# A change to a kernel

A Trainium2 kernel in Tile for eight cores. Each change is traced through the code before it is run; then its result is given, and at the end why.

## The inputs

From the reference program:

~~~python
kernel_name = 'mk_adj_preln_d4_adj_128_7f21da'
~~~

The reference program's inputs, by name, type and shape, before any split over the cores:

~~~text
x: bfloat16 [2708, 128]
adj: bfloat16 [2708, 2708]
L0_gnn_weight: bfloat16 [128, 128]
L0_gnn_att_src: bfloat16 [1, 128]
L0_gnn_att_dst: bfloat16 [1, 128]
L1_gnn_weight: bfloat16 [128, 128]
L2_gnn_W_n: bfloat16 [128, 128]
L2_gnn_b_n: bfloat16 [128]
L2_gnn_W_c: bfloat16 [128, 128]
L2_gnn_b_c: bfloat16 [128]
L2_gnn_gamma: bfloat16 [128]
L2_gnn_beta: bfloat16 [128]
L3_gnn_W: bfloat16 [128, 128]
L3_gnn_a: bfloat16 [1, 256]
~~~

## The kernel

This version passes the check below.

~~~python
import contextlib
import concourse.bass as bass
import concourse.tile as tile
from concourse import mybir
from concourse.masks import make_identity
N = 2708
F = 128
KT = 22
LT = KT - 1
MN = 128 * LT
MW = MN // 8
W = MW + 4
CH = (0, 112, 212)
RC = ((0, 126), (126, 126), (252, 88))
G = [list(range(8))]
BF = mybir.dt.bfloat16
FP = mybir.dt.float32
ACT = mybir.ActivationFunctionType
OP = mybir.AluOpType
def input_shard_spec():
    return {}
def kernel(tc: tile.TileContext, ins: dict, outs: list) -> None:
    nc = tc.nc
    out = outs[0]
    adj = ins["adj"]
    nc.scalar.preload_act_table_set("natural_log_exp_and_others")
    pid = nc.sync.partition_id()
    off = nc.s_assert_within(nc.sync.snap(pid * MW), 0, MN - MW)
    toff = nc.s_assert_within(nc.sync.snap(MN + 4 * pid - (pid // 5) * 20), MN, N - 4)
    pidv = nc.gpsimd.partition_id()
    with contextlib.ExitStack() as es:
        es.enter_context(nc.allow_low_precision("bf16 operands"))
        es.enter_context(tc.manual_schedule(engines={
            mybir.EngineType.PE, mybir.EngineType.Activation, mybir.EngineType.DVE, mybir.EngineType.SP}))
        sb = es.enter_context(tc.sbuf_pool(name="sb", bufs=1))
        wk = es.enter_context(tc.sbuf_pool(name="wk", bufs=2))
        ps = es.enter_context(tc.psum_pool(name="ps", bufs=1))
        def acc(dt=FP, shape=(128, W)):
            return ps.tile(list(shape), dt, name="acc", tag="acc", bufs=4)
        def feat(dt=FP, shape=(128, 2, 130)):
            return ps.tile(list(shape), dt, name="feat", tag="feat", bufs=2)
        def one(tag, dt=FP, shape=(128, W)):
            return ps.tile(list(shape), dt, name=tag, tag=tag, bufs=1)
        E0f = sb.tile([128, KT, 68], FP, name="E0")
        nc.gpsimd.memset(E0f[:, LT, :], 0.0)
        first = contextlib.ExitStack()
        cc0 = first.enter_context(tc.collective(replica_groups=G, shared_outs=[E0f[:]], sems=3))
        mm = nc.tensor.matmul
        act = nc.scalar.activation
        ve = nc.vector
        ident = sb.tile([128, 128], BF, name="ident")
        make_identity(nc, ident[:])
        ones = sb.tile([128, W], BF, name="ones")
        ve.memset(ones[:], 1.0)
        onesF = sb.tile([128, 128], BF, name="onesF")
        ve.memset(onesF[:], 1.0 / F)
        onesF32 = sb.tile([128, 1], FP, name="onesF32")
        ve.memset(onesF32[:], 1.0 / F)
        eps = sb.tile([128, 1], FP, name="eps")
        ve.memset(eps[:], 1e-5)
        tiny = sb.tile([128, 1], FP, name="tiny")
        ve.memset(tiny[:], 2.0 ** -62)
        degb = sb.tile([128, 1], FP, name="degb")
        ve.memset(degb[:], 1.0 + 1e-8)
        An = sb.tile([128, KT, W], BF, name="An")
        ve.memset(An[:, LT, :], 0.0)
        cen = sb.tile([128, 128], BF, name="cen")
        ve.tensor_sub(cen[:], ident[:], onesF[:])
        identF = sb.tile([128, 128], FP, name="identF")
        ve.tensor_copy(identF[:], ident[:])
        xn = sb.tile([85, 4, F], BF, name="xn")
        att = sb.tile([2, F], BF, name="att")
        vec = sb.tile([4, F], BF, name="vec")
        wt = {}
        def wload(eng, k):
            wt[k] = sb.tile([F, F], BF, name="w_" + k)
            eng.dma_start(out=wt[k][:], in_=ins[k][:, :])
        wload(nc.scalar, "L0_gnn_weight")
        for i, k in enumerate(["L0_gnn_att_src", "L0_gnn_att_dst"]):
            nc.scalar.dma_start(out=att[i:i + 1, :], in_=ins[k][:, :])
        nc.sync.dma_start(out=xn[0:84, :, :], in_=ins["x"][bass.ds(off, MW), :].rearrange("(p c) f -> p c f", c=4))
        nc.sync.dma_start(out=xn[84:85, :, :], in_=ins["x"][bass.ds(toff, 4), :].rearrange("(p c) f -> p c f", c=4))
        nc.gpsimd.dma_start(out=vec[0:2, :], in_=ins["L3_gnn_a"][:, :].rearrange("o (a f) -> (o a) f", a=2))
        for i, k in enumerate(["L2_gnn_gamma", "L2_gnn_beta"]):
            nc.gpsimd.dma_start(out=vec[2 + i:3 + i, :], in_=ins[k][:].rearrange("(o f) -> o f", o=1))
        mcol, tcol = bass.ds(off, MW), bass.ds(toff, 4)
        def an_load(t):
            nc.sync.dma_start(out=An[:, t:t + 7, 0:MW],
                              in_=adj[0:MN, mcol].rearrange("(p t) c -> p t c", t=LT)[:, t:t + 7, :])
        an_load(0)
        nc.sync.dma_start(out=An[:, 0:LT, MW:W], in_=adj[0:MN, tcol].rearrange("(p t) c -> p t c", t=LT))
        an_load(7)
        nc.sync.dma_start(out=An[0:N - MN, LT, 0:MW], in_=adj[MN:N, mcol])
        nc.sync.dma_start(out=An[0:N - MN, LT, MW:W], in_=adj[MN:N, tcol])
        brow = sb.tile([128, F], BF, name="brow")
        nc.gpsimd.memset(brow[:], 0.0)
        for i, k in enumerate(["L2_gnn_b_n", "L2_gnn_b_c"]):
            nc.gpsimd.dma_start(out=brow[i:i + 1, :], in_=ins[k][:].rearrange("(o f) -> o f", o=1))
        for k in ["L1_gnn_weight", "L2_gnn_W_n", "L2_gnn_W_c", "L3_gnn_W"]:
            wload(nc.gpsimd, k)
        fm = sb.tile([128, 8], FP, name="fm")
        nc.gpsimd.memset(fm[:], 1.0)
        nc.gpsimd.memset(fm[:, 5:8], 0.0)
        f0 = sb.tile([128, 1], FP, name="f0")
        nc.gpsimd.tensor_copy(f0[:], fm[:, bass.ds(pidv, 1)])
        Eb = []
        for i in range(2):
            t = sb.tile([128, KT, F], BF, name=f"E{i + 1}")
            nc.gpsimd.memset(t[:, LT, :], 0.0)
            Eb.append(t)
        Ug = sb.tile([128, KT, 3], FP, name="Ug")
        nc.gpsimd.memset(Ug[:, LT, :], 0.0)
        XW = sb.tile([128, KT, F], BF, name="XW")
        nc.gpsimd.memset(XW[:, LT, :], 0.0)
        S0f = sb.tile([128, 3, 68], FP, name="S0")
        nc.gpsimd.memset(S0f[:, :, 64], 0.0)
        def nat(t):
            return t[:, 0:MW].rearrange("f (t q) -> f q t", q=16)
        def tq(t):
            return t[:, 0:MW].rearrange("f (q t) -> f t q", t=LT)
        def split(t):
            return t[:, 0:MW].rearrange("f (t q) -> f t q", q=16)
        def mmv(p, w, src, view, start=True, stop=True):
            if view is None:
                mm(p[:], w, src[:], start=start, stop=stop)
            else:
                mm(p[:, 0:MW], w, view(src), start=start, stop=False)
                mm(p[:, MW:W], w, src[:, MW:W], start=False, stop=stop)
        def warm(n):
            if n:
                p = one("wm")
                for _ in range(n):
                    mm(p[:], ones[:, 0:128], ones[:], start=True, stop=True)
        def centre(parts, p=None, stop=True):
            first = p is None
            p = p or (acc(), acc())
            for i, (x, view) in enumerate(parts):
                for q in p:
                    mmv(q, cen[:], x, view, start=(first and i == 0), stop=(stop and i == len(parts) - 1))
            return p
        def norm_front(p, wx, n, name, fill=0, mid=None):
            sq = wk.tile([128, W], BF, name="sq")
            act(sq[:], p[0][:], ACT.Square)
            hr = sb.tile([128, W], BF, name="hr" + name)
            ve.tensor_scalar(hr[:], p[1][:], 0.0, None, OP.max)
            warm(fill)
            pv = one("yp", FP, (128, 4))
            for c, a in enumerate(CH):
                mm(pv[:, c:c + 1], sq[:, a:a + 128], onesF[:, 0:1], start=True, stop=True)
            hp = [feat(FP, (128, 1, 130)), feat(FP, (128, 2, 130))]
            for c, a in enumerate(CH):
                mm(hp[c > 0][:, max(c - 1, 0), 0:n], hr[:, a:a + 128], wx, start=True, stop=True)
            pr = acc()
            mm(pr[:], onesF[:], sq[:], start=True, stop=True)
            if mid:
                mid()
            lv3 = wk.tile([128, 3], FP, name="lv3")
            act(lv3[:], pv[:, 0:3], ACT.Ln, bias=eps[:])
            rs3 = wk.tile([128, 3], FP, name="rs3")
            act(rs3[:], lv3[:], ACT.Exp, scale=-0.5)
            return hr, hp, rs3, pr
        def row_scale(pr, s=slice(0, W), dst=None, lv=None):
            if lv is None:
                lv = wk.tile([128, W], FP, name="lv")
                act(lv[:, s], pr[:, s], ACT.Ln, bias=eps[:])
            rs = dst if dst is not None else wk.tile([128, W], FP, name="rs")
            act(rs[:, s], lv[:, s], ACT.Exp, scale=-0.5)
            return rs
        def scaled(dst, hp, s3):
            nc.scalar.mul(dst[:, 0, 0:F], hp[0][:, 0, 0:F], s3[:, 0:1])
            ve.tensor_mul(dst[:, 1:3, 0:F], hp[1][:, :, 0:F], s3[:, 1:3].unsqueeze(2).to_broadcast([128, 2, F]))
        def send_chunk(cc, sem, dst, src, c):
            a = (0, 0, 12)[c]
            inc = cc.remote_dma_broadcast_einops(
                dst[:, 7 * c:7 * c + 7, :], src[a:a + 112, c, :], remote_sem=sem,
                repeat="R (t q) f -> S (R q) t f", sizes={"q": 16})
            if c == 2:
                inc += cc.remote_dma_broadcast_einops(
                    dst[0:32, LT, :], src[124:128, 2, :], remote_sem=sem, repeat="R p f -> S (R p) f")
            return inc
        def landed(cc, sem, dst, c, inc):
            cc.wait_inc(sem, inc, acquire=[dst[:, 7 * c:(7 * c + 7 if c < 2 else KT), :]])
        def send_all(cc, src, E):
            incs = [send_chunk(cc, cc.sems[c], E, src, c) for c in range(3)]
            for c in range(3):
                landed(cc, cc.sems[c], E, c, incs[c])
        def gather_nodes(src, E):
            with tc.collective(replica_groups=G, shared_outs=[E[:]], sems=3) as cc:
                send_all(cc, src, E)
            return E
        def transposed(k, p, i):
            nc.tensor.transpose(p[:, i, :], wt[k][:], ident[:])
        def replicated(col, name):
            t = sb.tile([F, 128], BF, name=name)
            nc.scalar.mul(t[:], ones[:, 0:128], col)
            return t
        warm(7)
        pw0 = one("yp", BF, (128, 1, 128))
        transposed("L0_gnn_weight", pw0, 0)
        W0T = sb.tile([F, F], BF, name="W0T")
        nc.scalar.copy(W0T[:], pw0[:, 0, :])
        warm(3)
        paT = feat(BF, (128, 4))
        nc.tensor.transpose(paT[:, 0:2], att[:], ident[0:2, 0:2])
        aT = sb.tile([128, 2], BF, name="aT")
        ve.tensor_copy(aT[:], paT[:, 0:2])
        warm(1)
        pw = feat(FP, (128, 2))
        mm(pw[:], wt["L0_gnn_weight"][:], aT[:], start=True, stop=True)
        wsd = sb.tile([F, 2], BF, name="wsd")
        ve.tensor_copy(wsd[:], pw[:])
        wd0 = sb.tile([F, 1], FP, name="wd0")
        ve.tensor_copy(wd0[:], pw[:, 1:2])
        wd0r = replicated(wd0[:], "wd0r")
        warm(2)
        pt = acc(BF, (128, 4, 86))
        for c in range(4):
            nc.tensor.transpose(pt[:, c, 0:85], xn[:, c, :], ident[0:85, 0:85])
        xb = sb.tile([128, W], BF, name="xb0")
        xbv = xb[:].rearrange("f (p c) -> f c p", c=4)
        nc.scalar.copy(xbv[:, 0:2, :], pt[:, 0:2, 0:85])
        ve.tensor_copy(xbv[:, 2:4, :], pt[:, 2:4, 0:85])
        warm(1)
        p1 = centre([(xb, tq)])
        x0 = sb.tile([128, W], FP, name="x0")
        hr0, hp0, rs0, pr0 = norm_front(p1, W0T[:], F, "0", fill=2)
        pa = one("wm", FP, (128, 4))
        for c, a in enumerate(CH):
            mm(pa[:, c:c + 1], hr0[:, a:a + 128], wsd[:, 0:1], start=True, stop=True)
        pd = acc()
        mm(pd[:], wd0r[:], hr0[:], start=True, stop=True)
        S0 = S0f[:].bitcast(BF)
        ve.tensor_mul(S0f[:, :, 66], pa[:, 0:3], rs0[:])
        u3 = wk.tile([128, 3], FP, name="u3")
        act(u3[:], S0f[:, :, 66], ACT.Exp)
        us3 = wk.tile([128, 3], FP, name="us3")
        ve.tensor_scalar(S0f[:, :, 67], S0f[:, :, 66], -0.8, None, OP.mult)
        ve.tensor_mul(us3[:], u3[:], rs0[:])
        act(S0f[:, :, 65], S0f[:, :, 66], ACT.Exp, scale=-0.8)
        scaled(S0, hp0, us3)
        nc.scalar.copy(S0[:, :, F], u3[:])
        send_all(cc0, S0f, E0f)
        first.close()
        E0 = E0f[:].bitcast(BF)
        gate = S0[:, 2, 0:2]
        nc.gpsimd.tensor_scalar(An[:, 14, 0:2], gate, 0.0, None, OP.mult)
        Ar = []
        for c, (r0, n) in enumerate(RC):
            t = sb.tile([n, KT * 128], BF, name=f"Ar{c}")
            nc.gpsimd.memset(t[:, N:], 0.0)
            nc.gpsimd.tensor_scalar(t[:, 0:2], gate[0:n], 0.0, None, OP.mult)
            Ar.append(t)
        def ar_load(c):
            r0, n = RC[c]
            m = min(n, MW - r0)
            nc.sync.dma_start(out=Ar[c][0:m, 0:N], in_=adj[bass.ds(off + r0, m), :])
            if m < n:
                nc.sync.dma_start(out=Ar[c][m:n, 0:N], in_=adj[bass.ds(toff, 4), :])
        ar_load(0)
        an_load(14)
        ar_load(1)
        ar_load(2)
        rs = row_scale(pr0)
        dl = wk.tile([128, W], FP, name="z")
        ve.tensor_mul(tq(dl), split(pd), split(rs))
        ve.tensor_mul(dl[:, MW:W], pd[:, MW:W], rs[:, MW:W])
        WT = sb.tile([F, 3, F], BF, name="WT")
        WnT, WcT, W3T = WT[:, 0, :], WT[:, 1, :], WT[:, 2, :]
        warm(2)
        pwT = acc(BF, (128, 3, 128))
        for i, k in enumerate(["L2_gnn_W_n", "L2_gnn_W_c", "L3_gnn_W"]):
            transposed(k, pwT, i)
        pvT = one("yp", BF, (128, 4))
        nc.tensor.transpose(pvT[:], vec[:], ident[0:4, 0:4])
        warm(8)
        p0 = sb.tile([128, W], BF, name="p0")
        act(p0[:], dl[:], ACT.Exp, scale=0.8)
        vT = sb.tile([128, 4], BF, name="vT")
        nc.scalar.copy(vT[:], pvT[:])
        vTf = sb.tile([128, 4], FP, name="vTf")
        nc.scalar.copy(vTf[:], pvT[:])
        nc.scalar.copy(WT[:], pwT[:])
        p1 = centre([(xb, tq)], stop=False)
        zn, zd = acc(), acc()
        AT = sb.tile([128, KT, W], BF, name="AT")
        dcol = sb.tile([128, 3], FP, name="dcol")
        ve.memset(dcol[:], 0.0)
        junkA = wk.tile([128, KT, 512], BF, name="D", bufs=2).rearrange("p t c -> p (t c)")[:, 0:N]
        def flip(c, t0, m, pool=feat):
            n = RC[c][1]
            p = pool(BF, (128, m, n))
            for i in range(m):
                t = t0 + i
                nc.tensor.transpose(p[:, i, :], Ar[c][:, t:MN:LT] if t < LT else Ar[c][:, MN:], ident[0:n, 0:n])
            return c, t0, m, p
        def flipped(cp, c, t0, m, p):
            r0, n = RC[c]
            k = min(n, MW - r0)
            cp(AT[:, t0:t0 + m, 0:MW].rearrange("p m (t q) -> p m q t", q=16)[:, :, r0 // LT:(r0 + k) // LT, :],
               p[:, :, 0:k].rearrange("p m (q t) -> p m q t", t=LT))
            if k < n:
                cp(AT[:, t0:t0 + m, MW:W], p[:, :, k:n])
        tbs = {}
        def numer(g):
            for t in range(2):
                mm(zn[:], E0[:, g + t, 0:F], tbs[g][:, t, :], start=(g + t == 0), stop=(g + t == KT - 1))
        AC = (2,)
        def capped(g, eng):
            d = wk.tile([128, 2, W], BF, name="d0", bufs=4)
            for t in range(2):
                if eng is ve:
                    ve.tensor_scalar(d[:, t, :], p0[:], E0f[:, g + t, 65:66], None, OP.max)
                else:
                    r = wk.tile([128, W], FP, name="lv")
                    act(r[:], dl[:], ACT.Relu, bias=E0f[:, g + t, 66:67])
                    act(d[:, t, :], r[:], ACT.Exp, scale=0.8, bias=E0f[:, g + t, 67:68])
            return d
        def degree(c):
            n = RC[c][1]
            act(junkA[0:n, :], Ar[c][:, 0:N], ACT.Copy, accum_out=dcol[0:n, c:c + 1])
        ds, tas = {0: capped(0, ve)}, {}
        ds[2 * AC[0]] = capped(2 * AC[0], nc.scalar)
        zn, zd = acc(), acc()
        pw3 = one("yp", FP, (128, 2))
        mm(pw3[:], W3T, vT[:, 0:2], start=True, stop=True)
        w3c = sb.tile([F, 2], FP, name="w3c")
        nc.scalar.copy(w3c[:], pw3[:])
        W3x = sb.tile([F, F + 2], BF, name="W3x")
        nc.gpsimd.tensor_copy(W3x[:, 0:F], wt["L3_gnn_W"][:])
        nc.scalar.copy(W3x[:, F:F + 2], w3c[:])
        nc.gpsimd.tensor_copy(x0[:], xb[:])
        degree(0)
        def square(g):
            tbs[g] = wk.tile([128, 2, W], BF, name="tb", bufs=5)
            eng = nc.gpsimd if g // 2 in (0, 1, 3, 5, 6, 8) else ve
            eng.tensor_mul(tbs[g][:], An[:, g:g + 2, :], tas[g][:])
        for i, g in enumerate(range(0, KT, 2)):
            if g + 2 < KT and g + 2 not in ds:
                ds[g + 2] = capped(g + 2, ve)
            tas[g] = ta = wk.tile([128, 2, W], BF, name="ta", bufs=4)
            ve.tensor_mul(ta[:], An[:, g:g + 2, :], ds[g][:])
            if i in (0, 1, 3, 5, 6, 8):
                square(g)
            if i - 1 in (2, 4, 7, 9):
                square(g - 2)
            for t in range(2):
                mm(zd[:], E0[:, g + t, F:F + 1].to_broadcast([128, 128]), ta[:, t, :],
                   start=(g + t == 0), stop=(g + t == KT - 1))
            if i >= 2:
                numer(g - 4)
            if i == 4:
                flipped(nc.scalar.copy, *flip(0, 0, 8))
                degree(1)
                degree(2)
        square(KT - 2)
        fl = flip(0, 16, 6)
        flipped(ve.tensor_copy, *fl)
        numer(KT - 4)
        numer(KT - 2)
        lz = wk.tile([128, W], FP, name="lv")
        act(lz[:], zd[:], ACT.Ln)
        rz = wk.tile([128, W], FP, name="rs")
        act(rz[:], lz[:], ACT.Exp, scale=-1.0)
        dg = one("wm")
        for c, (r0, n) in enumerate(RC):
            k = min(n, MW - r0)
            o = dg[:, 0:MW].rearrange("p (t q) -> p q t", q=16)[:, r0 // LT:(r0 + k) // LT, :]
            lhs_ = dcol[0:n, c:c + 1].to_broadcast([n, 128])
            mm(o, lhs_, identF[0:n, 0:k], start=(c == 0), stop=False)
            if k < n:
                mm(dg[:, MW:W], lhs_, identF[0:n, k:n], start=False, stop=True)
        ld = wk.tile([128, W], FP, name="lv")
        act(ld[:], dg[:], ACT.Ln, bias=degb[:])
        z = wk.tile([128, W], BF, name="zb")
        ve.tensor_mul(z[:], zn[:], rz[:])
        dis = sb.tile([128, W], FP, name="dis")
        act(dis[:], ld[:], ACT.Exp, scale=-0.5)
        W1 = wt["L1_gnn_weight"]
        centre([(z, tq)], p1)
        d3 = sb.tile([128, 3], FP, name="d3")
        def mid1():
            p = acc(FP, (128, 4))
            for c, a in enumerate(CH):
                mm(p[:, c:c + 1], dis[:, a:a + 128], onesF32[:], start=True, stop=True)
            ve.tensor_copy(d3[:], p[:, 0:3])
        hr1, hp1, rs1, pr1 = norm_front(p1, W1[:], F, "1", fill=0, mid=mid1)
        fl = [flip(1, 0, 8, acc), flip(2, 0, 11, acc)]
        s1 = wk.tile([128, 3], FP, name="us3")
        ve.tensor_mul(s1[:], rs1[:], d3[:])
        S1 = wk.tile([128, 3, F], BF, name="S")
        scaled(S1, hp1, s1)
        E1 = gather_nodes(S1, Eb[0])
        lv = wk.tile([128, W], FP, name="lv")
        act(lv[:], pr1[:], ACT.Ln, bias=eps[:])
        fl += [flip(0, 8, 8), flip(1, 8, 8), flip(2, 11, 11, lambda dt, sh: one("yp", dt, sh)), flip(1, 16, 6)]
        for i, f in enumerate(fl):
            flipped(ve.tensor_copy if i in (1, 2, 4) else nc.scalar.copy, *f)
        rs = row_scale(pr1, lv=lv)
        wcr = replicated(w3c[:, 0:1], "wcr")
        wrr = replicated(w3c[:, 1:2], "wrr")
        rd = wk.tile([128, W], FP, name="z")
        ve.tensor_mul(rd[:], rs[:], dis[:])
        g1 = sb.tile([128, W], BF, name="g1")
        ve.tensor_mul(g1[:], hr1[:], rd[:])
        x1 = sb.tile([128, W], FP, name="x1")
        ve.tensor_add(split(x1), tq(z), tq(x0))
        ve.tensor_add(x1[:, MW:W], z[:, MW:W], x0[:, MW:W])
        x1b = sb.tile([128, W], BF, name="x1b")
        ve.tensor_copy(x1b[:], x1[:])
        dz = wk.tile([128, W], FP, name="dz")
        ve.tensor_scalar(dz[:], dg[:], 0.0, None, OP.is_equal)
        dz2 = sb.tile([128, W], FP, name="dz2")
        ve.tensor_add(dz2[:], dz[:], dg[:])
        dzb = sb.tile([128, W], BF, name="dzb")
        nc.gpsimd.tensor_copy(dzb[:], dz2[:])
        a1 = acc()
        for t in range(KT):
            mm(a1[:], E1[:, t, 0:F], AT[:, t, :], start=(t == 0), stop=(t == KT - 1))
            if t == 18:
                mm(a1[:], W1[:], g1[:], start=False, stop=False)
        p1 = centre([(x1b, None)], stop=False)
        y1 = wk.tile([128, W], BF, name="zb")
        ve.scalar_tensor_tensor(y1[:], a1[:], 0.0, dis[:], OP.max, OP.mult)
        warm(2)
        centre([(y1, None)], p1)
        hr2, hp2, rs2, pr2 = norm_front(p1, WnT, F, "2", fill=2)
        S2 = wk.tile([128, 3, F], BF, name="S")
        scaled(S2, hp2, rs2)
        E2 = gather_nodes(S2, Eb[1])
        rs = row_scale(pr2)
        rd2 = wk.tile([128, W], FP, name="z")
        ve.tensor_mul(rd2[:], rs[:], dz2[:])
        h2 = sb.tile([128, W], BF, name="h2")
        ve.tensor_mul(h2[:], hr2[:], rd2[:])
        x2 = sb.tile([128, W], FP, name="x2")
        ve.tensor_add(x2[:], y1[:], x1[:])
        x2b = sb.tile([128, W], BF, name="x2b")
        ve.tensor_copy(x2b[:], x2[:])
        idg = sb.tile([128, W], FP, name="idg")
        ve.reciprocal(idg[:, 0:MW].rearrange("f (q t) -> f q t", t=LT), nat(dz2))
        ve.reciprocal(idg[:, MW:W], dz2[:, MW:W])
        ve.tensor_scalar(idg[:, MW:W], idg[:, MW:W], f0[:], None, OP.mult)
        warm(8)
        a2 = acc()
        mmv(a2, brow[:], dzb, nat, start=True, stop=False)
        for t in range(KT):
            mm(a2[:], E2[:, t, 0:F], An[:, t, :], start=False, stop=(t == KT - 1))
            if t == 6:
                mmv(a2, WcT, h2, nat, start=False, stop=False)
        p1 = centre([(x2b, None)], stop=False)
        pre = sb.tile([128, W], FP, name="pre")
        st = wk.tile([128, 2], FP, name="st")
        ve.scalar_tensor_tensor(pre[:], a2[:], 1.0, idg[:], OP.mult, OP.mult, accum_out=st[:, 0:1])
        junk = wk.tile([128, W], FP, name="z")
        act(junk[:], pre[:], ACT.Square, scale=float(N) ** 0.5, accum_out=st[:, 1:2])
        warm(18)
        es2 = sb.tile([128, 8, 2], FP, name="es2")
        with tc.collective(replica_groups=G, shared_outs=[es2[:]], sems=1) as cc:
            inc = cc.remote_dma_broadcast_einops(es2[:], st[:], remote_sem=cc.sems[0], repeat="R p f -> S p R f")
            cc.wait_inc(cc.sems[0], inc, acquire=[es2[:]])
        tot = wk.tile([128, 2], FP, name="tot")
        ve.tensor_reduce(tot[:], es2[:].rearrange("p r s -> p s r"), mybir.AxisListType.X, OP.add)
        nvar = wk.tile([128, 1], FP, name="nvar")
        ve.scalar_tensor_tensor(nvar[:], tot[:, 0:1], tot[:, 0:1], tot[:, 1:2], OP.mult, OP.subtract)
        mu = wk.tile([128, 1], FP, name="mu")
        ve.tensor_scalar(mu[:], tot[:, 0:1], 1.0 / N, None, OP.mult)
        lb = wk.tile([128, 1], FP, name="lb")
        act(lb[:], nvar[:], ACT.Ln, bias=eps[:], scale=-1.0 / (float(N) * N))
        rb = wk.tile([128, 1], FP, name="rb")
        act(rb[:], lb[:], ACT.Exp, scale=-0.5)
        pm = wk.tile([128, W], FP, name="z")
        ve.tensor_scalar(pm[:], pre[:], mu[:], vTf[:, 2:3], OP.subtract, OP.mult)
        y2 = wk.tile([128, W], BF, name="zb")
        act(y2[:], pm[:], ACT.Relu, bias=vTf[:, 3:4], scale=rb[:])
        centre([(y2, tq)], p1)
        hr3, hp3, rs3, pr3 = norm_front(p1, W3x[:], F + 2, "3", fill=2)
        pc = acc()
        mm(pc[:], wcr[:], hr3[:], start=True, stop=True)
        HD = 64
        rsr = sb.tile([128, W], FP, name="rsr")
        cr = wk.tile([128, W], FP, name="z")
        vown = sb.tile([128, W], BF, name="vown")
        vrow = sb.tile([128, 8, W], BF, name="vrow")
        S3 = wk.tile([128, 3, F], BF, name="S")
        rc3 = wk.tile([128, 2, 3], FP, name="rc3")
        row_scale(pr3, slice(0, HD), rsr)
        for c, (h, k) in enumerate(((0, 0), (1, 0), (1, 1))):
            ve.tensor_scalar(rc3[:, :, c], hp3[h][:, k, F:F + 2], rs3[:, c:c + 1], None, OP.mult)
        ve.tensor_mul(cr[:, 0:HD], pc[:, 0:HD], rsr[:, 0:HD])
        U3 = sb.tile([128, 3, 3], FP, name="U3")
        act(U3[:, :, 0], rc3[:, 1, :], ACT.Exp)
        act(U3[:, :, 1], rc3[:, 1, :], ACT.Exp, scale=0.01)
        act(U3[:, :, 2], rc3[:, 0, :], ACT.Exp, scale=0.99)
        act(vown[:, 0:HD], cr[:, 0:HD], ACT.Exp, scale=0.99)
        w3n = wk.tile([128, 3], FP, name="w3n")
        pq = one("yp")
        mm(pq[:], wrr[:], hr3[:], start=True, stop=True)
        warm(17)
        gather = contextlib.ExitStack()
        cc3 = gather.enter_context(tc.collective(replica_groups=G, shared_outs=[Ug[:], vrow[:], XW[:]], sems=4))
        i1 = cc3.remote_dma_broadcast_einops(vrow[:, :, 0:HD], vown[:, 0:HD], remote_sem=cc3.sems[1],
                                             repeat="R p f -> S p R f")
        i0 = sum(send_chunk(cc3, cc3.sems[0], Ug, U3, c) for c in range(3))
        cc3.wait_inc(cc3.sems[1], i1, acquire=[vrow[:, :, 0:HD]])
        cc3.wait_inc(cc3.sems[0], i0, acquire=[Ug[:]])
        act(w3n[:], rc3[:, 1, :], ACT.Exp, scale=0.99)
        row_scale(pr3, slice(HD, W), rsr)
        rr_ = wk.tile([128, W], FP, name="z")
        wrow = sb.tile([128, W], BF, name="wrow")
        def rest_of_gather(t):
            if t == 1:
                ve.tensor_mul(cr[:, HD:W], pc[:, HD:W], rsr[:, HD:W])
                act(vown[:, HD:W], cr[:, HD:W], ACT.Exp, scale=0.99)
                i2 = cc3.remote_dma_broadcast_einops(vrow[:, :, HD:W], vown[:, HD:W], remote_sem=cc3.sems[2],
                                                     repeat="R p f -> S p R f")
                cc3.wait_inc(cc3.sems[2], i2, acquire=[vrow[:, :, HD:W]])
            if t == 3:
                scaled(S3, hp3, rs3)
                i3 = sum(send_chunk(cc3, cc3.sems[3], XW, S3, c) for c in range(3))
                cc3.wait_inc(cc3.sems[3], i3, acquire=[XW[:]])
                gather.close()
            if t == 5:
                ve.tensor_mul(rr_[:], pq[:], rsr[:])
                act(wrow[:], rr_[:], ACT.Exp, scale=0.99)
        groups = [[0, 1, 2, 3], [4, 5, 6, 7], [8, 9, 10, 11], [12, 13, 14, 15], [16, 17, 18, 19], [20]]
        Dtiles = {}
        def den_group(js):
            D = wk.tile([128, KT, 512], BF, name="D", bufs=2)
            for i, j in enumerate(js):
                Dtiles[j] = (D, i)
            a, n = js[0], len(js)
            for t in range(KT):
                ve.tensor_scalar(
                    D[:, t, 0:128 * n].rearrange("p (j r q) -> p j r q", r=8, q=16),
                    vrow[:, :, 16 * a:16 * (a + n)].rearrange("p r (j q) -> p j r q", q=16),
                    Ug[:, t, 0:1], Ug[:, t, 1:2], OP.mult, OP.max)
                yield t
        def lhs(j, t):
            D, i = Dtiles[j]
            return D[:, t, 128 * i:128 * i + 128]
        yp = [feat(FP, (128, F)), feat(FP, (128, F)), one("yp", FP, (128, F))]
        nums, ats = {}, {}
        cnt = [0]
        def new_num(j):
            nums[j] = acc() if cnt[0] % 5 < 4 else one("wm")
            cnt[0] += 1
        def att(num, j, s, at):
            n = s.stop - s.start
            ab = wk.tile([128, W], FP, name="ab")
            act(ab[:, 0:n], num[:, 0:n], ACT.Abs)
            ln = wk.tile([128, W], FP, name="ln")
            act(ln[:, 0:n], ab[:, 0:n], ACT.Ln, bias=tiny[:])
            rr = wk.tile([128, W], BF, name="rr")
            act(rr[:, 0:n], ln[:, 0:n], ACT.Exp, scale=-2.0)
            d2 = wk.tile([128, W], BF, name="d2")
            ve.tensor_scalar(d2[:, 0:n], wrow[:, s], Ug[:, j, 2:3], 1.0, OP.mult, OP.max)
            dn = wk.tile([128, W], BF, name="dn")
            ve.tensor_mul(dn[:, 0:n], num[:, 0:n], d2[:, 0:n])
            ve.tensor_mul(at[:, s], dn[:, 0:n], rr[:, 0:n])
        def post(j):
            ats[j] = wk.tile([128, W], BF, name="at", bufs=6)
            att(nums.pop(j), j, slice(0, W), ats[j])
        ydone = [0] * 3
        def ymm(j, cs=(0, 1, 2)):
            for c in cs:
                ydone[c] += 1
                at, xw = (ats[j][:, CH[c]:CH[c] + 128], XW[:, j, :]) if j < LT else (ats[j][:, c, :], XW[0:20, j, :])
                mm(yp[c][:], at, xw, start=(ydone[c] == 1), stop=(ydone[c] == KT))
        for j in groups[0]:
            new_num(j)
        for t in den_group(groups[0]):
            for j in groups[0]:
                mm(nums[j][:], lhs(j, t), AT[:, t, :], start=(t == 0), stop=(t == KT - 1))
            rest_of_gather(t)
        vt = sb.tile([128, 20], BF, name="vt")
        nc.gpsimd.tensor_copy(vt[:].rearrange("p (r q) -> p r q", q=4), vrow[:, 0:5, MW:W])
        Dt = sb.tile([128, KT, 20], BF, name="Dt")
        nc.gpsimd.tensor_mul(Dt[:], vt[:].unsqueeze(1).to_broadcast([128, KT, 20]),
                             Ug[:, :, 0:1].to_broadcast([128, KT, 20]))
        x3 = sb.tile([128, W], FP, name="x3")
        for _ in den_group(groups[1]):
            pass
        ahead = den_group(groups[2])
        pending = list(groups[0])
        todo = list(groups[0])
        LAST = groups[-1][-1]
        ve.tensor_tensor(Dt[:], Dt[:], Ug[:, :, 1:2].to_broadcast([128, KT, 20]), op=OP.max)
        def tail_nodes():
            nt = acc() if cnt[0] % 5 < 4 else one("wm")
            cnt[0] += 1
            ntv = nt[:, 0:60].rearrange("p (c j) -> p c j", c=3)
            for t in range(KT):
                for c, a in enumerate(CH):
                    mm(ntv[:, c, :], AT[:, t, a:a + 128], Dt[:, t, :],
                       start=(t == 0 and c == 0), stop=(t == KT - 1 and c == 2))
            ab = wk.tile([128, 60], FP, name="abt")
            act(ab[:], nt[:, 0:60], ACT.Abs)
            ln = wk.tile([128, 60], FP, name="lnt")
            act(ln[:], ab[:], ACT.Ln, bias=tiny[:])
            rr = wk.tile([128, 60], BF, name="rrt")
            act(rr[:], ln[:], ACT.Exp, scale=-2.0)
            d2 = wk.tile([128, 3, 20], BF, name="d2t")
            for c in range(3):
                ve.tensor_scalar(d2[:, c, :], vt[:], w3n[:, c:c + 1], 1.0, OP.mult, OP.max)
            dn = wk.tile([128, 60], BF, name="dnt")
            ve.tensor_mul(dn[:], nt[:, 0:60], d2[:].rearrange("p c j -> p (c j)"))
            at = wk.tile([128, 3, 20], BF, name="att")
            ve.tensor_mul(at[:].rearrange("p c j -> p (c j)"), dn[:], rr[:])
            return at
        def tail_turned(at):
            p = one("wm", BF, (20, 3, 128)) if cnt[0] % 5 == 4 else acc(BF, (20, 3, 128))
            cnt[0] += 1
            for c in range(3):
                nc.tensor.transpose(p[:, c, :], at[:, c, :], ident[:])
            ats[LT] = sb.tile([20, 3, 128], BF, name="atT")
            ve.tensor_copy(ats[LT][:], p[:])
        for gi in range(1, len(groups)):
            for i, j in enumerate(groups[gi]):
                if j == LAST:
                    continue
                while todo:
                    post(todo.pop(0))
                    next(ahead, None)
                if i == 0 and gi > 1:
                    for _ in ahead:
                        pass
                    ahead = den_group(groups[gi + 1]) if gi + 1 < len(groups) else iter(())
                new_num(j)
                for t in range(KT):
                    mm(nums[j][:], lhs(j, t), AT[:, t, :], start=(t == 0), stop=(t == KT - 1))
                for _ in range(6):
                    next(ahead, None)
                post(j)
                pending.append(j)
                if gi == 2 and i == 1:
                    at_tail = tail_nodes()
                if gi == 2 and i == 2:
                    tail_turned(at_tail)
                    pending.append(LT)
                for _ in range(2):
                    if len(pending) > 2:
                        ymm(pending.pop(0))
            if gi == 2:
                ve.tensor_add(split(x3), tq(y2), split(x2))
                ve.tensor_add(x3[:, MW:W], y2[:, MW:W], x2[:, MW:W])
                xh = sb.tile([128, W], BF, name="xh")
                ve.tensor_copy(xh[:], x3[:])
                xl = sb.tile([128, W], BF, name="xl")
                ve.tensor_sub(xl[:], x3[:], xh[:])
        ats[LAST] = wk.tile([128, W], BF, name="at", bufs=6)
        pieces = (slice(0, 128), slice(128, 240), slice(240, W))
        lastn = [acc() for _ in range(3)]
        yt = sb.tile([128, 3, F], BF, name="yt")
        def give(c):
            ve.tensor_scalar(yt[:, c, :], yp[c][:], U3[:, c, 1:2], None, OP.mult)
        for c, s in enumerate(pieces):
            for t in range(KT):
                mm(lastn[c][:, 0:s.stop - s.start], lhs(LAST, t), AT[:, t, s], start=(t == 0), stop=(t == KT - 1))
            if c == 0:
                while pending:
                    ymm(pending.pop(0))
            if c > 0:
                ymm(LAST, (c - 1,))
                give(c - 1)
            att(lastn[c], LAST, s, ats[LAST])
        fo = [acc(FP, (128, F)) for _ in range(3)]
        warm(6)
        ymm(LAST, (2,))
        give(2)
        EY = gather_nodes(yt, Eb[0])
        for c, a in enumerate(CH):
            mm(fo[c][:], xh[:, a:a + 128], ident[:], start=True, stop=False)
            mm(fo[c][:], xl[:, a:a + 128], ident[:], start=False, stop=False)
        warm(5)
        on = sb.tile([128, 3, F], BF, name="on")
        eo = sb.tile([128, KT, F], BF, name="eo")
        with tc.collective(replica_groups=G, shared_outs=[eo[:]], sems=3) as cc:
            for ts in (range(7), range(7, 14), range(14, KT)):
                for c, a in enumerate(CH):
                    for t in ts:
                        mm(fo[c][:], AT[:, t, a:a + 128], EY[:, t, 0:F], start=False, stop=(t == KT - 1))
                    if ts[-1] == KT - 1:
                        ve.tensor_copy(on[:, c, :], fo[c][:])
                        inc = send_chunk(cc, cc.sems[c], eo, on, c)
                        landed(cc, cc.sems[c], eo, c, inc)
        ov = out[0:MN, :].rearrange("(p t) f -> p t f", t=LT)
        for c in range(3):
            eng = nc.scalar if c == 1 else nc.sync
            eng.dma_start(out=ov[:, 7 * c:7 * c + 7, :], in_=eo[:, 7 * c:7 * c + 7, :])
        nc.scalar.dma_start(out=out[MN:N, :], in_=eo[0:N - MN, LT, :])
~~~

## The check

Each version is built for the chip and then run in the instruction-level simulator with its race detector on. The run must end, and the outputs must be finite and agree with the reference within bounds. A version can fail by a data race, a semaphore race, a deadlock, NaN or inf, wrong values, a read of memory that it has not written, or a refusal by the build. The simulator fills memory that was never written with NaN and refuses most reads of bytes that still belong to an earlier tile. Tile gives a tile its slot at its first write; tiles of one tag take their slots in the order in which the code first writes them, while other ready work may be reordered; a deadlock over slots is found when the kernel is built.

## Change 1, to the kernel above

~~~diff
--- before.py
+++ after.py
@@ -138,11 +138,14 @@
                 for q in p:
                     mmv(q, cen[:], x, view, start=(first and i == 0), stop=(stop and i == len(parts) - 1))
             return p
-        def norm_front(p, wx, n, name, fill=0, mid=None):
+        def norm_front(p, wx, n, name, fill=0, by=None):
             sq = wk.tile([128, W], BF, name="sq")
             act(sq[:], p[0][:], ACT.Square)
             hr = sb.tile([128, W], BF, name="hr" + name)
-            ve.tensor_scalar(hr[:], p[1][:], 0.0, None, OP.max)
+            if by is None:
+                ve.tensor_scalar(hr[:], p[1][:], 0.0, None, OP.max)
+            else:
+                ve.scalar_tensor_tensor(hr[:], p[1][:], 0.0, by, OP.max, OP.mult)
             warm(fill)
             pv = one("yp", FP, (128, 4))
             for c, a in enumerate(CH):
@@ -152,8 +155,6 @@
                 mm(hp[c > 0][:, max(c - 1, 0), 0:n], hr[:, a:a + 128], wx, start=True, stop=True)
             pr = acc()
             mm(pr[:], onesF[:], sq[:], start=True, stop=True)
-            if mid:
-                mid()
             lv3 = wk.tile([128, 3], FP, name="lv3")
             act(lv3[:], pv[:, 0:3], ACT.Ln, bias=eps[:])
             rs3 = wk.tile([128, 3], FP, name="rs3")
@@ -169,14 +170,16 @@
         def scaled(dst, hp, s3):
             nc.scalar.mul(dst[:, 0, 0:F], hp[0][:, 0, 0:F], s3[:, 0:1])
             ve.tensor_mul(dst[:, 1:3, 0:F], hp[1][:, :, 0:F], s3[:, 1:3].unsqueeze(2).to_broadcast([128, 2, F]))
-        def send_chunk(cc, sem, dst, src, c):
+        def send_tail(cc, sem, dst, src):
+            return cc.remote_dma_broadcast_einops(
+                dst[0:32, LT, :], src[124:128, 2, :], remote_sem=sem, repeat="R p f -> S (R p) f")
+        def send_chunk(cc, sem, dst, src, c, tail=True):
             a = (0, 0, 12)[c]
             inc = cc.remote_dma_broadcast_einops(
                 dst[:, 7 * c:7 * c + 7, :], src[a:a + 112, c, :], remote_sem=sem,
                 repeat="R (t q) f -> S (R q) t f", sizes={"q": 16})
-            if c == 2:
-                inc += cc.remote_dma_broadcast_einops(
-                    dst[0:32, LT, :], src[124:128, 2, :], remote_sem=sem, repeat="R p f -> S (R p) f")
+            if c == 2 and tail:
+                inc += send_tail(cc, sem, dst, src)
             return inc
         def landed(cc, sem, dst, c, inc):
             cc.wait_inc(sem, inc, acquire=[dst[:, 7 * c:(7 * c + 7 if c < 2 else KT), :]])
@@ -348,7 +351,7 @@
                    start=(g + t == 0), stop=(g + t == KT - 1))
             if i >= 2:
                 numer(g - 4)
-            if i == 4:
+            if i == 3:
                 flipped(nc.scalar.copy, *flip(0, 0, 8))
                 degree(1)
                 degree(2)
@@ -377,46 +380,34 @@
         act(dis[:], ld[:], ACT.Exp, scale=-0.5)
         W1 = wt["L1_gnn_weight"]
         centre([(z, tq)], p1)
-        d3 = sb.tile([128, 3], FP, name="d3")
-        def mid1():
-            p = acc(FP, (128, 4))
-            for c, a in enumerate(CH):
-                mm(p[:, c:c + 1], dis[:, a:a + 128], onesF32[:], start=True, stop=True)
-            ve.tensor_copy(d3[:], p[:, 0:3])
-        hr1, hp1, rs1, pr1 = norm_front(p1, W1[:], F, "1", fill=0, mid=mid1)
+        hr1, hp1, rs1, pr1 = norm_front(p1, W1[:], F, "1", by=dis[:])
         fl = [flip(1, 0, 8, acc), flip(2, 0, 11, acc)]
-        s1 = wk.tile([128, 3], FP, name="us3")
-        ve.tensor_mul(s1[:], rs1[:], d3[:])
         S1 = wk.tile([128, 3, F], BF, name="S")
-        scaled(S1, hp1, s1)
+        scaled(S1, hp1, rs1)
         E1 = gather_nodes(S1, Eb[0])
         lv = wk.tile([128, W], FP, name="lv")
         act(lv[:], pr1[:], ACT.Ln, bias=eps[:])
-        fl += [flip(0, 8, 8), flip(1, 8, 8), flip(2, 11, 11, lambda dt, sh: one("yp", dt, sh)), flip(1, 16, 6)]
+        fl += [flip(0, 8, 8), flip(1, 8, 8), flip(2, 11, 11, lambda dt, sh: one("yp", dt, sh))]
         for i, f in enumerate(fl):
-            flipped(ve.tensor_copy if i in (1, 2, 4) else nc.scalar.copy, *f)
-        rs = row_scale(pr1, lv=lv)
-        wcr = replicated(w3c[:, 0:1], "wcr")
-        wrr = replicated(w3c[:, 1:2], "wrr")
-        rd = wk.tile([128, W], FP, name="z")
-        ve.tensor_mul(rd[:], rs[:], dis[:])
-        g1 = sb.tile([128, W], BF, name="g1")
-        ve.tensor_mul(g1[:], hr1[:], rd[:])
+            flipped(nc.scalar.copy if i in (0, 3) else ve.tensor_copy, *f)
         x1 = sb.tile([128, W], FP, name="x1")
-        ve.tensor_add(split(x1), tq(z), tq(x0))
-        ve.tensor_add(x1[:, MW:W], z[:, MW:W], x0[:, MW:W])
+        nc.gpsimd.tensor_add(split(x1), tq(z), tq(x0))
+        nc.gpsimd.tensor_add(x1[:, MW:W], z[:, MW:W], x0[:, MW:W])
         x1b = sb.tile([128, W], BF, name="x1b")
-        ve.tensor_copy(x1b[:], x1[:])
-        dz = wk.tile([128, W], FP, name="dz")
-        ve.tensor_scalar(dz[:], dg[:], 0.0, None, OP.is_equal)
-        dz2 = sb.tile([128, W], FP, name="dz2")
-        ve.tensor_add(dz2[:], dz[:], dg[:])
-        dzb = sb.tile([128, W], BF, name="dzb")
-        nc.gpsimd.tensor_copy(dzb[:], dz2[:])
+        nc.gpsimd.tensor_copy(x1b[:], x1[:])
         a1 = acc()
         for t in range(KT):
+            if t == 8:
+                flipped(nc.scalar.copy, *flip(1, 16, 6))
+                rs = row_scale(pr1, lv=lv)
+                g1 = sb.tile([128, W], BF, name="g1")
+                ve.tensor_mul(g1[:], hr1[:], rs[:])
+                wcr = replicated(w3c[:, 0:1], "wcr")
+                wrr = replicated(w3c[:, 1:2], "wrr")
+                dgs = wk.tile([128, W], FP, name="dz")
+                nc.scalar.copy(dgs[:], dg[:])
             mm(a1[:], E1[:, t, 0:F], AT[:, t, :], start=(t == 0), stop=(t == KT - 1))
-            if t == 18:
+            if t == 20:
                 mm(a1[:], W1[:], g1[:], start=False, stop=False)
         p1 = centre([(x1b, None)], stop=False)
         y1 = wk.tile([128, W], BF, name="zb")
@@ -427,25 +418,33 @@
         S2 = wk.tile([128, 3, F], BF, name="S")
         scaled(S2, hp2, rs2)
         E2 = gather_nodes(S2, Eb[1])
+        dz = wk.tile([128, W], FP, name="dz")
+        ve.tensor_scalar(dz[:], dgs[:], 0.0, None, OP.is_equal)
+        dz2 = sb.tile([128, W], FP, name="dz2")
+        ve.tensor_add(dz2[:], dz[:], dgs[:])
+        dzb = sb.tile([128, W], BF, name="dzb")
+        nc.gpsimd.tensor_copy(dzb[:], dz2[:])
         rs = row_scale(pr2)
         rd2 = wk.tile([128, W], FP, name="z")
         ve.tensor_mul(rd2[:], rs[:], dz2[:])
         h2 = sb.tile([128, W], BF, name="h2")
         ve.tensor_mul(h2[:], hr2[:], rd2[:])
         x2 = sb.tile([128, W], FP, name="x2")
-        ve.tensor_add(x2[:], y1[:], x1[:])
+        nc.gpsimd.tensor_add(x2[:], y1[:], x1[:])
         x2b = sb.tile([128, W], BF, name="x2b")
-        ve.tensor_copy(x2b[:], x2[:])
+        nc.gpsimd.tensor_copy(x2b[:], x2[:])
+        ldz = wk.tile([128, W], FP, name="lv")
+        act(ldz[:], dz2[:], ACT.Ln)
         idg = sb.tile([128, W], FP, name="idg")
-        ve.reciprocal(idg[:, 0:MW].rearrange("f (q t) -> f q t", t=LT), nat(dz2))
-        ve.reciprocal(idg[:, MW:W], dz2[:, MW:W])
+        act(idg[:, 0:MW].rearrange("f (q t) -> f q t", t=LT), nat(ldz), ACT.Exp, scale=-1.0)
+        act(idg[:, MW:W], ldz[:, MW:W], ACT.Exp, scale=-1.0)
         ve.tensor_scalar(idg[:, MW:W], idg[:, MW:W], f0[:], None, OP.mult)
         warm(8)
         a2 = acc()
-        mmv(a2, brow[:], dzb, nat, start=True, stop=False)
         for t in range(KT):
-            mm(a2[:], E2[:, t, 0:F], An[:, t, :], start=False, stop=(t == KT - 1))
-            if t == 6:
+            mm(a2[:], E2[:, t, 0:F], An[:, t, :], start=(t == 0), stop=(t == KT - 1))
+            if t == 13:
+                mmv(a2, brow[:], dzb, nat, start=False, stop=False)
                 mmv(a2, WcT, h2, nat, start=False, stop=False)
         p1 = centre([(x2b, None)], stop=False)
         pre = sb.tile([128, W], FP, name="pre")
@@ -497,12 +496,14 @@
         mm(pq[:], wrr[:], hr3[:], start=True, stop=True)
         warm(17)
         gather = contextlib.ExitStack()
-        cc3 = gather.enter_context(tc.collective(replica_groups=G, shared_outs=[Ug[:], vrow[:], XW[:]], sems=4))
+        cc3 = gather.enter_context(tc.collective(replica_groups=G, shared_outs=[Ug[:], vrow[:], XW[:]], sems=5))
+        i0 = sum(send_chunk(cc3, cc3.sems[0], Ug, U3, c, tail=False) for c in range(3))
         i1 = cc3.remote_dma_broadcast_einops(vrow[:, :, 0:HD], vown[:, 0:HD], remote_sem=cc3.sems[1],
                                              repeat="R p f -> S p R f")
-        i0 = sum(send_chunk(cc3, cc3.sems[0], Ug, U3, c) for c in range(3))
+        i4 = send_tail(cc3, cc3.sems[4], Ug, U3)
+        cc3.wait_inc(cc3.sems[0], i0, acquire=[Ug[:, 0:LT, :]])
         cc3.wait_inc(cc3.sems[1], i1, acquire=[vrow[:, :, 0:HD]])
-        cc3.wait_inc(cc3.sems[0], i0, acquire=[Ug[:]])
+        cc3.wait_inc(cc3.sems[4], i4, acquire=[Ug[:, LT, :]])
         act(w3n[:], rc3[:, 1, :], ACT.Exp, scale=0.99)
         row_scale(pr3, slice(HD, W), rsr)
         rr_ = wk.tile([128, W], FP, name="z")
~~~

### Trace

1. Hunks in order.
- `norm_front`: `mid` goes, `by` comes; `hr` becomes `max(p[1],0)*by`.
- `send_tail` is split from `send_chunk`, with a `tail` flag.
- Layer-0 loop: `flip(0, 0, 8)` and degrees 1 and 2 move from i=4 to i=3.
- Layer 1: `d3`, `mid1` and `s1` go, with one `acc` tile. `flip(1, 16, 6)`, `rs`, `g1`, `wcr`, `wrr` and a new `dgs` copy (tag `dz`) move into the `a1` loop at t=8. `x1` and `x1b` go to gpsimd. The `W1` matmul moves from t=18 to t=20.
- Layer 2: `dz`, `dz2`, `dzb` move after the E2 gather. `x2` and `x2b` go to gpsimd. `idg` becomes Ln then Exp. The `brow` matmuls move to t=13, and `start` moves to t=0.
- `cc3`: 5 semaphores; the tail of `Ug` gets `sems[4]`.

2. `by=dis[:]`: is the column order the same? `dg` is written through `"p (t q) -> p q t"`, so it is in (t q) order. `centre([(z, tq)], p1)` puts `p1` in (t q) order. Column n of `hr` is thus scaled by its own `dis`. Old product: `hp1 * rs1 * d3`, where `d3` is the mean over 128 equal rows of `dis`. New: `(hr*dis)^T W * rs1`. These are equal up to bf16 rounding, because `dis` is positive and constant down a column. `g1` was `hr1*(rs*dis)` and is now `hr1*rs` with `dis` already inside: no factor is lost or doubled. `sq` reads `p[0]` without `dis`, as before.

3. Operands of that instruction: `p[1]` is PSUM, `dis` is SBUF fp32. The Trainium skill's PSUM page allows VectorE one PSUM tensor input, and there is one here. `dis` is written by `act(dis[:], ld[:], ACT.Exp, scale=-0.5)` before the call, so it has a writer.

4. Slots of `acc` (4): the written order is p1a, p1b, zn, zd, pr1, f1, f2, a1, p1a', p1b', pr2. The first unwritten `zn, zd` pair takes no slot. Does a tile need a release that stands later in the code? pr1 follows zd (read by `lz`), and that read comes earlier. f1 and f2 need zn and p1a or p1b, whose readers `z`, `sq`, `hr` are earlier. a1 needs the other of p1a and p1b. p1a' needs pr1, read by `act(lv[:], pr1[:], ...)`, or f1, copied in the loop over `fl`. At most three of these are live together here: pr1, f1, f2. No cycle of slots arises.

5. `feat` (2 slots): hp1 fills both until `scaled(S1, hp1, rs1)`. Then come flips (0,8,8) and (1,8,8), copied at i=2 on DVE and i=3 on ACT. At t=8 `flip(1, 16, 6)` takes one; both copies stand earlier. With five entries in `fl`, indices 0 and 3 go to ACT and 1, 2, 4 to DVE, as before for those entries.

6. Is `AT` whole before each read in the `a1` loop? Columns of c=1 for t=16..21 come from the late flip. Trips t=0..7 read tiles 0..7, covered by (0,0,8), (1,0,8), (2,0,11). Trip 8 emits the flip before its matmul and reads tile 8, from (0,8,8), (1,8,8), (2,0,11). Trip 16 reads tile 16, written by (0,16,6), the t=8 copy, and (2,11,11). Trip 21 is the same. The writer precedes the reader in code, so Tile adds the wait. PE transposes land in a feat bank and leave a1's written bits alone.

7. `dg` holds the only `wm` slot. Does a `warm` need it before its last reader? `norm_front` for "1" has `fill=0`, and `warm(0)` allocates nothing. The last reader is now `nc.scalar.copy(dgs[:], dg[:])` at t=8; the next `wm` is `warm(2)` after `y1`. The copy waits on nothing that `warm` makes. Closed.

8. Tag `dz`, 2 slots: `dgs` takes one and `dz` the other, both live until `dz2`. No third tile exists. Growth is 1360 bytes at most, in a tag that already has two slots.

9. `g1` is written at t=8 and read at t=20: `mm(a1[:], W1[:], g1[:], start=False, stop=False)`, before the t=21 stop. Its `lv` was written right after the gather; no other `lv` tile is allocated before t=8.

10. Gpsimd: `split(x1)`, `tq(z)`, `tq(x0)` are all SBUF, of shape [128, 21, 16], since MW = 336 = 21*16. No PSUM operand goes to GpSimd. The GPSIMD page warns that consecutive Pool instructions are no barrier between cores, but each one here reads the partitions its own core wrote, and Tile places the waits. `x1b` and `x2b` feed `centre` through tracked tiles. `z` of tag `zb` is freed after the Pool add, well before `y2` needs a third slot.

11. Loop at i=3: `numer(2)` needs `tbs[2]`, squared at i=1. ACT then waits on Ar loads issued on SP earlier; ACT owes the remaining DVE and PE trips nothing, because `ds[4]` was made before the loop. Early waiting costs time only.

12. `a2`: t=0 with `start=True` writes all 340 columns, so its bits cover both the MW part and the tail. At t=13 the four `mmv` matmuls add with `start=False, stop=False`; t=21 stops. `nat(dzb)` turns (t q) into natural order, matching `An`'s columns. `dzb` is written before the loop.

13. `idg`: `dz2` is the degree, or 1 where the degree is 0, so Ln is finite and nonnegative. `exp(-ln)` is the reciprocal within table error; both views are f q t. The `lv` slot for `ldz` is free, as the tiles before it have been read. A tolerance failure is unlikely in bf16 arithmetic.

14. `cc3`: chunks write `Ug[:, 0:21, :]` on `sems[0]`, the tail writes `Ug[0:32, 21, :]` on `sems[4]`. Could a semaphore be met by another's increment? Sem 0 counts three chunk sends, 1 the head of `vrow`, 2 its rest, 3 `XW`, 4 the tail: one purpose each. The acquires 0:LT and LT together cover `Ug`, and all `Ug` readers (`den_group`, `att`, `Dt`) come after. `XW`, `eo` and the other gathers keep `tail=True`. Whether the builder limits `sems=5` is not in the printed lines; nothing shows such a limit.

15. Weighing: no line breaks order, slots, values or coverage. The riskiest new access is the read of `Ug[:, 21, 0:1]` at the last trip of `den_group`, now under its own semaphore; `cc3.wait_inc(cc3.sems[4], i4, acquire=[Ug[:, LT, :]])` closes it. The forecast is that the version passes, with some doubt left for unseen limits of the collective.

Verdict before the run: it passes the check (chance of passing: 84 in 100).

### Result

The version passed the check.

## Why change 1 passed

A near version deadlocked:

~~~text
concourse.bass_interp.DeadlockException: Deadlock detected!
Tile wm_681 (needed by I-682, InstMatmult from kernel.py::133) is waiting for a slot of tag 'wm' (without tag= or offset=, a tile's tag is its name) of pool 'ps' (bufs=1); all of that tag's slots are held by wm_524.
If the tiles on a line above must be live at the same time, raise bufs= for their tag or give some of them another tag.
Core 0, ins I-683, InstMatmult from kernel.py::133 deadlocked waiting for instruction I-682, InstMatmult from kernel.py::133 to start in instruction I-683
[cut]
~~~

From that version to this one:

~~~diff
--- before.py
+++ after.py
@@ -405,4 +405,6 @@
                 wcr = replicated(w3c[:, 0:1], "wcr")
                 wrr = replicated(w3c[:, 1:2], "wrr")
+                dgs = wk.tile([128, W], FP, name="dz")
+                nc.scalar.copy(dgs[:], dg[:])
             mm(a1[:], E1[:, t, 0:F], AT[:, t, :], start=(t == 0), stop=(t == KT - 1))
             if t == 20:
@@ -418,7 +420,7 @@
         E2 = gather_nodes(S2, Eb[1])
         dz = wk.tile([128, W], FP, name="dz")
-        ve.tensor_scalar(dz[:], dg[:], 0.0, None, OP.is_equal)
+        ve.tensor_scalar(dz[:], dgs[:], 0.0, None, OP.is_equal)
         dz2 = sb.tile([128, W], FP, name="dz2")
-        ve.tensor_add(dz2[:], dz[:], dg[:])
+        ve.tensor_add(dz2[:], dz[:], dgs[:])
         dzb = sb.tile([128, W], BF, name="dzb")
         nc.gpsimd.tensor_copy(dzb[:], dz2[:])
~~~

The easiest place to break was the PSUM tag `wm`, which has one slot (`bufs=1`). `dg = one("wm")` holds it until its last reader. The next `wm` tile is in `warm(2)`, right after `y1`.

In the near version the last readers were `ve.tensor_scalar(dz[:], dg[:], ...)` and `ve.tensor_add(dz2[:], dz[:], dg[:])`, after the E2 gather. PE and DVE are listed in `tc.manual_schedule`, so they keep the written order. DVE reaches those reads only after the layer-2 `hr` and `scaled(S2, hp2, rs2)`. These need the matmuls of `centre([(y1, None)], p1)` and of `norm_front`, which stand behind `warm(2)` on PE. So `warm(2)` waits for `dg`'s release, and the release waits for PE.

The message gives the slot half: `wm_681`, needed by I-682, waits for a slot held by `wm_524`. Line 133 is the matmul inside `warm`, and the two versions differ only in the reads of `dg`, so these are the tile of that `warm(2)` and `dg`, though the message does not name them so.

The two differing hunks break the cycle. `nc.scalar.copy(dgs[:], dg[:])` at t=8 becomes the last read of `dg`, ahead of `warm(2)` and needing nothing behind it; `dz` and `dz2` read `dgs`. In the original kernel both DVE reads of `dg` stood before the `a1` loop, which protected it. The single slot comes from the code, the held slot from the message.

On a chip. No chip run of this version is shown, and a pass in the simulator leaves that open.

The trace in hindsight. Step 7 decided it: it found the single `wm` slot, made the t=8 copy the last reader and named the next tile, `warm(2)` after `y1`. Step 15 ranked the `Ug` tail as riskiest, but the near run points to `dg`.

Step 4 is false in its written order "zn, zd": `zd` is first written at i=0 and `zn` only at i=2, by `numer(0)`. Its "At most three of these are live together here" holds only from pr1 on; before that p1a, p1b, zd and zn fill all four `acc` slots from i=2 of the layer-0 loop. The conclusion that no cycle arises still stands.

Step 13's "nonnegative" rested on adjacency values that are not printed. The pass settles the `sems=5` doubt for this build and the tolerance of `idg` for the tested inputs.

To carry over. When reads of a PSUM tile in a one-slot tag are moved later on an engine kept in written order, check that its last reader still stands before the next tile of that tag and does not depend on instructions queued behind that tile.
